# A change to a kernel

A Trainium2 kernel in Tile. Each change is traced through the code before it is run; then its result is given, and at the end why.

## The inputs

From the reference program:

~~~python
kernel_name = 'mk_sandwich_d1_jaxref_r8_2bfc5d'
~~~

The reference program's inputs, by name, type and shape:

~~~text
L0_attn_x: float32 [8, 512, 128]
L0_attn_wq: float32 [1, 128, 128]
L0_attn_wk: float32 [1, 128, 128]
L0_attn_wv: float32 [1, 128, 128]
L0_attn_wo: float32 [1, 128, 128]
L0_ffn_g1: float32 [128]
L0_ffn_g2: float32 [128]
L0_ffn_w_down: float32 [128, 64]
L0_ffn_wq: float32 [64, 64]
L0_ffn_wk: float32 [64, 64]
L0_ffn_wv: float32 [64, 64]
L0_ffn_w_up: float32 [64, 128]
L0_ffn_router_w: float32 [128, 8]
L0_ffn_w1: float32 [8, 128, 256]
L0_ffn_w2: float32 [8, 256, 128]
L0_ffn_w3: float32 [8, 128, 256]
~~~

## The kernel

This version passes the check below.

~~~python
from contextlib import ExitStack
import concourse.bass as bass
import concourse.tile as tile
from concourse import mybir
from concourse.masks import make_identity
from concourse._compat import with_exitstack
F32 = mybir.dt.float32
BF16 = mybir.dt.bfloat16
I32 = mybir.dt.int32
AF = mybir.ActivationFunctionType
ALU = mybir.AluOpType
AX = mybir.AxisListType
P = 128
EPS = 1e-5
NEG_BF = -(2.0**100)
@with_exitstack
def kernel_body(
    ctx: ExitStack,
    tc: tile.TileContext,
    x: bass.AP,
    a_wq: bass.AP,
    a_wk: bass.AP,
    a_wv: bass.AP,
    a_wo: bass.AP,
    g1: bass.AP,
    g2: bass.AP,
    w_down: bass.AP,
    f_wq: bass.AP,
    f_wk: bass.AP,
    f_wv: bass.AP,
    w_up: bass.AP,
    router_w: bass.AP,
    w1: bass.AP,
    w2: bass.AP,
    w3: bass.AP,
    rope_a: bass.AP,
    rope_f: bass.AP,
    out: bass.AP,
):
    nc = tc.nc
    B, T, D = x.shape
    NT = T // P
    L = w_down.shape[1]
    H, HD, HP = 16, 4, 32
    NG = H // 4
    HR, S9 = P // 2, 9 * HD
    SM = HR - 3
    E, _, F = w1.shape
    FC = F // P
    GB = B // 2
    GT = GB * NT
    const = ctx.enter_context(tc.tile_pool(name="const", bufs=1))
    keep = ctx.enter_context(tc.tile_pool(name="keep", bufs=1))
    work = ctx.enter_context(tc.tile_pool(name="work", bufs=2))
    deep = ctx.enter_context(tc.tile_pool(name="deep", bufs=4))
    stat = ctx.enter_context(tc.tile_pool(name="stat", bufs=2))
    dram = ctx.enter_context(tc.tile_pool(name="dram", bufs=1, space=bass.MemoryType.DRAM))
    psum = {}
    def banks(stack, **bufs):
        for name, n in bufs.items():
            psum[name] = stack.enter_context(
                tc.tile_pool(name=f"ps_{name}_{n}", bufs=n, space=bass.MemoryType.PSUM)
            )
    def wide(name):
        return psum["wide"].tile([P, 2, 512], F32, tag="wide", name=name)
    def bank(name):
        return psum["bank"].tile([P, 512], F32, tag="bank", name=name)
    x_all = keep.tile([P, B * NT, D], F32, name="x_all")
    for b in range(B):
        nc.sync.dma_start(
            out=x_all[:, b * NT : (b + 1) * NT, :],
            in_=x[b].rearrange("(t p) d -> p t d", p=P),
        )
        if b == 0:
            ropea = const.tile([P, 2, T], F32, name="ropea")
            nc.sync.dma_start(out=ropea, in_=rope_a)
    wqk = const.tile([P, 2, 2, D], F32, name="wqk")
    for i, w in enumerate((a_wq, a_wk)):
        nc.scalar.dma_start(out=wqk[:, i, 0, :], in_=w[0])
        nc.scalar.dma_start(out=wqk[:, i, 1, 0 : D // 2], in_=w[0][:, D // 2 : D])
        nc.scalar.dma_start(out=wqk[:, i, 1, D // 2 : D], in_=w[0][:, 0 : D // 2])
    wv = const.tile([P, D], F32, name="wv")
    nc.scalar.dma_start(out=wv, in_=a_wv[0])
    wo = const.tile([P, D], F32, name="wo")
    nc.scalar.dma_start(out=wo, in_=a_wo[0])
    w1s = const.tile([P, E, F], F32, name="w1s")
    w3s = const.tile([P, E, F], F32, name="w3s")
    w2s = const.tile([P, E, FC, D], F32, name="w2s")
    for s in range(2):
        es = slice(s * E // 2, (s + 1) * E // 2)
        nc.sync.dma_start(out=w1s[:, es, :], in_=w1[es].rearrange("e d f -> d e f"))
        nc.sync.dma_start(out=w3s[:, es, :], in_=w3[es].rearrange("e d f -> d e f"))
        nc.sync.dma_start(
            out=w2s[:, es, :, :], in_=w2[es].rearrange("e (c f) d -> f e c d", f=P)
        )
    ident = const.tile([P, P], F32, name="ident")
    make_identity(nc, ident)
    half = const.tile([P, 2 * GT], F32, name="half")
    nc.gpsimd.memset(half, -0.5)
    q_rows, k_rows = [], []
    for i in range(2):
        q_rows.append(keep.tile([P, H // 2, T], BF16, name=f"q_rows{i}"))
        rows = keep.tile([P, H // 2, T], BF16, name=f"k_rows{i}")
        k_rows.append(rows)
    vpads = []
    for i in range(NG):
        pad = keep.tile([P, NT, 4, HP], F32, name=f"vpad{i}")
        vpads.append(pad)
    def fill():
        for i, pad in enumerate(vpads):
            nc.gpsimd.memset(pad, 0.0)
            nc.gpsimd.memset(pad[:, :, :, i * 2 * HD + HD : i * 2 * HD + HD + 1], 1.0)
            yield
        fixed = const.tile([P // 2, 1, T], BF16, name="fixed")
        nc.gpsimd.memset(fixed[: P // 4], 1.0)
        nc.gpsimd.memset(fixed[P // 4 :], 0.0)
        for rows in k_rows:
            for h in range(2):
                at = h * HR + SM
                nc.sync.dma_start(
                    out=rows[at : at + 3], in_=fixed[:3].to_broadcast([3, H // 2, T])
                )
        for rows in q_rows + k_rows:
            for h in range(2):
                at = h * HR + S9
                nc.sync.dma_start(
                    out=rows[at : at + SM - S9],
                    in_=fixed[P // 4 : P // 4 + SM - S9].to_broadcast([SM - S9, H // 2, T]),
                )
        yield
    h_all = keep.tile([P, B * NT, D], F32, name="h_all")
    tT_all = keep.tile([P, B, T], F32, name="tT_all")
    gate_all = keep.tile([P, B * NT, E], F32, name="gate_all")
    def root(x, tag):
        n = x.shape[1]
        y = stat.tile([P, n], F32, tag=f"root_{tag}", name=f"root_{tag}")
        nc.gpsimd.tensor_tensor(y, x, half[:, :n], ALU.pow)
        return y
    def moments(src, n0, tag, n=NT):
        st = stat.tile([P, n, 6], F32, tag="bnst", name=f"bnst_{tag}_{n0}")
        mv = stat.tile([P, n, 2], F32, tag=f"mv_{tag}", name=f"mv_{tag}_{n0}")
        for i in range(n):
            nc.vector.bn_stats(st[:, i, :], src[:, n0 + i, :])
        for i in range(n):
            nc.vector.bn_aggr(mv[:, i, :], st[:, i, :])
        return mv
    def ln_stats(src, n0, tag, n=NT):
        mv = moments(src, n0, tag, n)
        ve = stat.tile([P, n], F32, tag="ve", name=f"ve_{tag}_{n0}")
        nc.vector.tensor_scalar(ve, mv[:, :, 1], EPS, None, ALU.add)
        return mv, root(ve, tag)
    def ln_apply(dst, src, st, i):
        mv, rstd = st
        nc.vector.tensor_scalar(
            dst, src, mv[:, i, 0:1], rstd[:, i : i + 1], ALU.subtract, ALU.mult
        )
    def transposed(src, name, rows=P):
        ps = bank(name)
        for t in range(NT):
            nc.tensor.transpose(ps[:rows, t * P : (t + 1) * P], src[:, t, :], ident)
        return ps
    wvo = const.tile([P, D], F32, name="wvo")
    def fuse_projections():
        ps = bank("wvo_ps")
        nc.tensor.transpose(ps[:, :P], wv, ident)
        wvT = work.tile([P, D], F32, tag="sq", name="wvT", bufs=1)
        nc.scalar.copy(wvT, ps[:, :P])
        ps = bank("wvo_ps2")
        nc.tensor.matmul(ps[:, :P], wvT, wo, start=True, stop=True)
        mean = stat.tile([P, 1], F32, tag="wvo_mean", name="wvo_mean", bufs=1)
        nc.vector.tensor_reduce(mean, ps[:, :P], AX.X, ALU.add)
        nc.vector.tensor_scalar(mean, mean, 1.0 / D, None, ALU.mult)
        nc.vector.tensor_scalar(wvo, ps[:, :P], mean, None, ALU.subtract)
    def minus_product(a, b, tag, name):
        d = stat.tile([P, b.shape[1]], F32, tag=tag, name=name)
        nc.gpsimd.tensor_tensor(d, a, b, ALU.mult)
        nc.gpsimd.tensor_scalar(d, d, -1.0, None, ALU.mult)
        return d
    x_stats, h_scale = {}, {}
    def stats_x(b):
        mv, rstd = ln_stats(x_all, b * NT, "x")
        x_stats[b] = minus_product(mv[:, :, 0], rstd, "shift_x", f"shift_x_{b}"), rstd
    class Wide:
        def __init__(self, b):
            self.b = b
            self.tiles = slice(b * NT, (b + 1) * NT)
            self.probs, self.roped = [], []
        def norm(self):
            b = self.b
            shift, rstd = x_stats.pop(b)
            self.xn = work.tile([P, NT, D], F32, tag="xn", name=f"xn_{b}")
            for t in range(NT):
                nc.scalar.activation(
                    self.xn[:, t, :],
                    x_all[:, b * NT + t, :],
                    AF.Identity,
                    bias=shift[:, t : t + 1],
                    scale=rstd[:, t : t + 1],
                )
        def turn(self):
            ps = transposed(self.xn, f"xnT_ps_{self.b}")
            self.xnT = work.tile([P, T], F32, tag="xnT", name=f"xnT_{self.b}")
            nc.scalar.copy(self.xnT, ps)
        def project(self, i):
            b = self.b
            pq = wide(f"pq_{b}_{i}")
            for s in range(2):
                nc.tensor.matmul(pq[:, s, :], wqk[:, i, s, :], self.xnT, start=True, stop=True)
            two = deep.tile([P, 2, T], F32, tag="pk", name=f"two_{b}_{i}", bufs=5)
            nc.vector.tensor_tensor(two, pq, ropea, ALU.mult)
            r = work.tile([P, T], F32, tag=f"roped{i}", name=f"roped_{b}_{i}", bufs=1)
            nc.gpsimd.tensor_tensor(r, two[:, 0, :], two[:, 1, :], ALU.add)
            self.roped.append(r)
        def values(self):
            pv = bank(f"pv_{self.b}")
            for t in range(NT):
                nc.tensor.matmul(
                    pv[:, t * P : (t + 1) * P],
                    self.xnT[:, t * P : (t + 1) * P],
                    wvo,
                    start=True,
                    stop=True,
                )
            self.v = work.tile([P, NT, D], F32, tag="v", name=f"v_{self.b}")
            nc.scalar.copy(self.v, pv.rearrange("p (t d) -> p t d", d=D))
        def scores(self, half):
            b = self.b
            q, k = self.roped
            if half == 0:
                self.sums = work.tile([P, NT], F32, tag="sums", name=f"sums_{b}")
            sc = wide(f"sc_{b}_{half}")
            for i in range(2):
                t = 2 * half + i
                n = (t + 1) * P
                nc.tensor.matmul(sc[:, i, :n], q[:, t * P : n], k[:, :n], start=True, stop=False)
                nc.tensor.matmul(sc[:, i, t * P : n], ident_bf, mask_a, start=False, stop=True)
            for i in range(2):
                t = 2 * half + i
                n = (t + 1) * P
                nmax = deep.tile([P, 1], F32, tag="nmax", name=f"nmax_{b}_{t}")
                nc.vector.tensor_reduce(nmax, sc[:, i, :n], AX.X, ALU.max, negate=True)
                p = deep.tile([P, T], F32, tag="p", name=f"p_{b}_{t}")
                nc.scalar.activation(
                    p[:, :n],
                    sc[:, i, :n],
                    AF.Exp,
                    bias=nmax,
                    accum_out=self.sums[:, t : t + 1],
                )
                self.probs.append(p)
        def turn_probs(self, *tiles):
            b = self.b
            if 0 in tiles:
                self.pT = work.tile([P, 10 * P], F32, tag="pT", name=f"pT_{b}", bufs=1)
            parts = [(t, j) for t in tiles for j in range(t + 1)]
            n, at = len(parts) * P, tiles[0] * (tiles[0] + 1) // 2 * P
            ps = bank(f"pT_ps_{b}_{tiles[0]}")
            for i, (t, j) in enumerate(parts):
                nc.tensor.transpose(
                    ps[:, i * P : (i + 1) * P], self.probs[t][:, j * P : (j + 1) * P], ident
                )
            nc.scalar.copy(self.pT[:, at : at + n], ps[:, :n])
        def weigh(self):
            self.pr = bank(f"pr_{self.b}")
            for t in range(NT):
                for j in range(t + 1):
                    at = (t * (t + 1) // 2 + j) * P
                    nc.tensor.matmul(
                        self.pr[:, t * P : (t + 1) * P],
                        self.pT[:, at : at + P],
                        self.v[:, j, :],
                        start=(j == 0),
                        stop=(j == t),
                    )
            self.rinv = work.tile([P, NT], F32, tag="rinv", name=f"rinv_{self.b}")
            nc.vector.reciprocal(self.rinv, self.sums)
            nc.vector.tensor_tensor(
                h_all[:, self.tiles, :],
                self.pr.rearrange("p (t d) -> p t d", d=D),
                self.rinv.unsqueeze(2).to_broadcast([P, NT, D]),
                ALU.mult,
            )
        def norm_result(self):
            self.r = ln_stats(h_all, self.b * NT, "r")[1]
        def add(self):
            n0 = self.b * NT
            for t in range(NT):
                nc.vector.scalar_tensor_tensor(
                    x_all[:, n0 + t, :],
                    h_all[:, n0 + t, :],
                    self.r[:, t : t + 1],
                    x_all[:, n0 + t, :],
                    ALU.mult,
                    ALU.add,
                )
        def close(self):
            self.norm_result()
            yield
            self.add()
            yield
            self.norm_sum()
            yield
        def norm_sum(self):
            b = self.b
            mv = moments(x_all, b * NT, "h")
            ve = stat.tile([P, 2 * NT], F32, tag="ve2", name=f"ve2_{b}")
            nc.vector.tensor_scalar(ve[:, :NT], mv[:, :, 1], EPS, None, ALU.add)
            nc.vector.tensor_scalar(ve[:, NT:], mv[:, :, 1], 1.0 + EPS, EPS**2, ALU.mult, ALU.add)
            kept = keep.tile([P, 2, 2 * NT], F32, name=f"h_scale_{b}")
            nc.gpsimd.tensor_tensor(kept[:, 0, :], ve, half[:, : 2 * NT], ALU.pow)
            for i in range(2):
                at = slice(i * NT, (i + 1) * NT)
                nc.gpsimd.tensor_tensor(kept[:, 1, at], mv[:, :, 0], kept[:, 0, at], ALU.mult)
            nc.gpsimd.tensor_scalar(kept[:, 1, :], kept[:, 1, :], -1.0, None, ALU.mult)
            h_scale[b] = kept
    batches = [Wide(b) for b in range(B)]
    with tc.manual_schedule():
        stats_x(0)
        batches[0].norm()
        stats_x(1)
    wdown = const.tile([P, L], F32, name="wdown")
    nc.gpsimd.dma_start(out=wdown, in_=w_down)
    wqkv = const.tile([L, 3, L], F32, name="wqkv")
    for i, w in enumerate((f_wq, f_wk, f_wv)):
        nc.gpsimd.dma_start(out=wqkv[:, i, :], in_=w)
    wup = const.tile([L, D], F32, name="wup")
    nc.gpsimd.dma_start(out=wup, in_=w_up)
    wr = const.tile([P, E], F32, name="wr")
    nc.gpsimd.dma_start(out=wr, in_=router_w)
    g1c = const.tile([P, 1], F32, name="g1c")
    nc.gpsimd.dma_start(out=g1c, in_=g1.rearrange("(p o) -> p o", o=1))
    g2c = const.tile([P, 1], F32, name="g2c")
    nc.gpsimd.dma_start(out=g2c, in_=g2.rearrange("(p o) -> p o", o=1))
    ropef = const.tile([P, NT, 2, HD], F32, name="ropef")
    nc.gpsimd.dma_start(out=ropef, in_=rope_f.rearrange("(t p) s d -> p t s d", p=P))
    ident_bf = const.tile([P, P], BF16, name="ident_bf")
    nc.vector.tensor_copy(ident_bf, ident)
    mask_a = const.tile([P, P], BF16, name="mask_a")
    nc.gpsimd.memset(mask_a, 0.0)
    nc.gpsimd.affine_select(
        out=mask_a,
        in_=mask_a,
        compare_op=ALU.is_ge,
        fill=NEG_BF,
        base=0,
        pattern=[[-1, P]],
        channel_multiplier=1,
    )
    def half_masks(name, sign):
        m = const.tile([P, 2, P], BF16, name=name)
        nc.gpsimd.memset(m, 0.0)
        for i in range(2):
            for h in range(2):
                at = m[i * HR : (i + 1) * HR, h, :]
                nc.gpsimd.affine_select(
                    out=at,
                    in_=at,
                    compare_op=ALU.is_ge,
                    fill=NEG_BF,
                    base=sign * HR * h,
                    pattern=[[-sign, P]],
                    channel_multiplier=sign,
                )
        return m
    mask_q = half_masks("mask_q", -1)
    mask_k = half_masks("mask_k", 1)
    order = const.tile([P, E], F32, name="order")
    for e in range(E):
        nc.gpsimd.memset(order[:, e : e + 1], float(E - e))
    def split(thirds, x, r):
        a, b, c = thirds
        nc.gpsimd.tensor_copy(a, x)
        nc.gpsimd.tensor_tensor(r, x, a, ALU.subtract)
        yield
        nc.gpsimd.tensor_copy(b, r)
        nc.gpsimd.tensor_tensor(c, r, b, ALU.subtract)
    made = {}
    def scaled(dst, b, t, i):
        nc.gpsimd.tensor_scalar(
            dst,
            x_all[:, b * NT + t, :],
            h_scale[b][:, 0, i + t : i + t + 1],
            h_scale[b][:, 1, i + t : i + t + 1],
            ALU.mult,
            ALU.add,
        )
    wg = const.tile([P, 3, L], F32, name="wg")
    wqk4 = const.tile([P, 2, 2, HD, H], F32, name="wqk4")
    rope4 = const.tile([P, 2, T], F32, name="rope4")
    def prepare():
        ps = bank("wdT_ps")
        nc.tensor.transpose(ps[:L, :P], wdown, ident)
        wdT = work.tile([L, D], F32, tag="cT", name="wdT", bufs=1)
        nc.scalar.copy(wdT, ps[:L, :P])
        yield
        ps = bank("wg_ps")
        nc.tensor.matmul(
            ps[:, : 3 * L], wdT, wqkv.rearrange("l a n -> l (a n)"), start=True, stop=True
        )
        nc.scalar.activation(
            wg.rearrange("p a n -> p (a n)"), ps[:, : 3 * L], AF.Copy, scale=g1c
        )
        yield
        for s in range(2):
            for i in range(2):
                for d in range(HD):
                    nc.gpsimd.tensor_copy(
                        wqk4[:, s, i, d, :].rearrange("p (g c) -> p c g", g=NG),
                        wg[:, i, :].rearrange("p (c g d) -> p c g d", g=NG, d=HD)[
                            :, :, :, d ^ s
                        ],
                    )
            yield
        wide4 = work.tile([P, NT * 2, P], F32, tag="two4", name="rope_wide", bufs=1)
        for i in range(2):
            nc.vector.tensor_copy(
                wide4[:, :, i * L : (i + 1) * L].rearrange("p n (d h) -> p n d h", h=H),
                ropef.rearrange("p t s d -> p (t s) d").unsqueeze(3).to_broadcast(
                    [P, NT * 2, HD, H]
                ),
            )
            yield
        for s in range(2):
            ps = transposed(wide4[:, s::2, :], f"rope_ps_{s}")
            nc.scalar.copy(rope4[:, s, :], ps)
            yield
    def queue(b):
        return nc.sync if b < 2 else nc.gpsimd
    def ffn_front(b):
        hs = work.tile([P, NT, D], F32, tag="hs", name=f"hs_{b}", bufs=1)
        for t in range(NT):
            scaled(hs[:, t, :], b, t, NT)
            if t % 2:
                yield
        yield
        ps = transposed(hs, f"hT_ps_{b}")
        hT = work.tile([P, T], F32, tag="hT", name=f"hT_{b}", bufs=1)
        nc.scalar.copy(hT, ps)
        yield
        yield
        pqk = wide(f"pqk_{b}")
        for s in range(2):
            nc.tensor.matmul(
                pqk[:, s, :],
                wqk4[:, s].rearrange("p i d h -> p (i d h)"),
                hT,
                start=True,
                stop=True,
            )
        two = work.tile([P, 2, T], F32, tag="two4", name=f"two4_{b}", bufs=1)
        nc.vector.tensor_tensor(two, pqk, rope4, ALU.mult)
        yield
        pv = bank(f"pvs_{b}")
        for t in range(NT):
            nc.tensor.matmul(
                pv[:, t * L : (t + 1) * L],
                hT[:, t * P : (t + 1) * P],
                wg[:, 2, :],
                start=True,
                stop=True,
            )
        vs = work.tile([P, NT, H, HD], F32, tag="vs", name=f"vs_{b}", bufs=3)
        nc.scalar.copy(vs, pv[:, : NT * L].rearrange("p (t h d) -> p t h d", h=H, d=HD))
        rot = work.tile([P, T], F32, tag="hs", name=f"rot_{b}", bufs=1)
        nc.gpsimd.tensor_tensor(rot, two[:, 0, :], two[:, 1, :], ALU.add)
        yield
        thirds = work.tile([P, 3, T], BF16, tag="thirds", name=f"thirds_{b}", bufs=1)
        left = work.tile([P, 2, T], F32, tag="two4", name=f"left_{b}", bufs=1)
        yield from split([thirds[:, i, :] for i in range(3)], rot, left[:, 0, :])
        q_dram = dram.tile([3, 3, HD, H, T], BF16, name=f"q_dram_{b}")
        k_dram = dram.tile([3, 3, HD, H, T], BF16, name=f"k_dram_{b}")
        for r in range(3):
            for dst, src in (
                (q_dram[r], thirds[:L, r : r + 1, :].to_broadcast([L, 3, T])),
                (k_dram[r], thirds[L:]),
            ):
                queue(b).dma_start(out=dst.rearrange("a d h t -> (d h) a t"), in_=src)
            yield
        made[b] = q_dram, k_dram, vs
    def load_rows(b):
        for rows, src in zip((q_rows[b % 2], k_rows[b % 2]), made[b][0:2]):
            halves = src.rearrange("r a d (p i) t -> i (r a d) p t", i=2)
            for i in range(2):
                queue(b).dma_start(out=rows[i * HR : i * HR + S9], in_=halves[i])
    class Unit:
        def __init__(self, n):
            self.b, self.g = divmod(n, NG)
            self.n = n
            self.name = f"{self.b}_{self.g}"
            self.q, self.k = q_rows[self.b % 2], k_rows[self.b % 2]
            self.p = {}
            self.sc = {}
        def values(self):
            nc.gpsimd.tensor_copy(
                vpads[self.g][:, :, :, self.g * 2 * HD : self.g * 2 * HD + HD],
                made[self.b][2][:, :, self.g :: NG, :],
            )
        def mask(self, out, which, i):
            at = slice(i * HR, (i + 1) * HR)
            for h in range(2):
                nc.tensor.matmul(
                    out[:, :, h * HR : (h + 1) * HR],
                    which[at, h, :],
                    ident_bf[at, at].unsqueeze(1).to_broadcast([HR, out.shape[1], HR]),
                    start=False,
                    stop=(h == 1),
                )
        def rowwise(self, parts):
            if parts == ((NT - 1, 0),):
                self.nm = work.tile([P, 2, 2, NT], F32, tag="nm", name=f"nm_{self.name}")
            sc = self.sc[parts] = wide(f"sm_{self.name}_{parts[0][0]}_{parts[0][1]}")
            c, ends = 0, []
            for t, pair in parts:
                n = (t + 1) * P
                for i in range(2):
                    at = slice(i * HR, i * HR + SM)
                    nc.tensor.matmul(
                        sc[:, i, c : c + n],
                        self.q[at, 2 * self.g + pair, t * P : n],
                        self.k[at, 2 * self.g + pair, :n],
                        start=(c == 0),
                        stop=False,
                    )
                c += n
                ends.append(c // P - 1)
            for i in range(2):
                blocks = sc[:, i, :].rearrange("p (c n) -> p c n", n=P)
                self.mask(blocks[:, ends[0] :: max(ends[-1] - ends[0], 1), :], mask_q, i)
        def highest(self, parts):
            sc = self.sc.pop(parts)
            c = 0
            if len({t for t, _ in parts}) == 1:
                parts = ((parts[0][0], tuple(pair for _, pair in parts)),)
            for t, pair in parts:
                pairs = pair if isinstance(pair, tuple) else (pair,)
                n, w = (t + 1) * P, len(pairs)
                nc.vector.tensor_reduce(
                    self.nm[:, :, pairs[0] : pairs[0] + w, t],
                    sc[:, :, c : c + w * n].rearrange("p i (c n) -> p i c n", n=n),
                    AX.X,
                    ALU.max,
                    negate=True,
                )
                c += w * n
        def lower(self):
            self.m3 = work.tile([P, 2, 3, 2, NT], BF16, tag="m3", name=f"m3_{self.name}")
            left = work.tile([P, 2, 2, NT], F32, tag="nmr", name=f"nmr_{self.name}")
            for _ in split([self.m3[:, :, k] for k in range(3)], self.nm, left):
                pass
        def turn_m(self):
            n = 2 * 3 * 2 * NT
            ps = psum["bank"].tile([P, 2, T], BF16, tag="bank", name=f"m3T_{self.name}_ps")
            nc.tensor.transpose(
                ps[:n, 0, :P], self.m3.rearrange("p i k c t -> p (i k c t)"), ident_bf
            )
            m3T = work.tile([n, P], BF16, tag="m3T", name=f"m3T_{self.name}")
            nc.scalar.copy(m3T, ps[:n, 0, :P])
            for i in range(2):
                for k in range(3):
                    at, row = (3 * i + k) * 2 * NT, i * HR + SM + k
                    nc.sync.dma_start(
                        out=self.q[row : row + 1, 2 * self.g : 2 * self.g + 2, :].rearrange(
                            "r p (t c) -> r (p t) c", c=P
                        ),
                        in_=m3T[at : at + 2 * NT, :],
                    )
        def columnwise(self, parts):
            sc = self.sc[parts] = wide(f"sT_{self.name}_{parts[0][0]}_{parts[0][1]}")
            c = 0
            for j, pair in parts:
                n = T - j * P
                for i in range(2):
                    at = slice(i * HR, (i + 1) * HR)
                    nc.tensor.matmul(
                        sc[:, i, c : c + n],
                        self.k[at, 2 * self.g + pair, j * P : (j + 1) * P],
                        self.q[at, 2 * self.g + pair, j * P :],
                        start=(c == 0),
                        stop=False,
                    )
                last = c
                c += n
            for i in range(2):
                blocks = sc[:, i, : last + P].rearrange("p (c n) -> p c n", n=P)
                self.mask(blocks[:, :: max(last // P, 1), :], mask_k, i)
        def weights(self, parts):
            sc = self.sc.pop(parts)
            p = deep.tile(
                [P, 2, T], F32, tag="pk", name=f"pk_{self.name}_{parts[0][0]}_{parts[0][1]}", bufs=5
            )
            c = 0
            for j, pair in parts:
                last, c = c, c + T - j * P
                self.p[j, pair] = p[:, :, last:c]
            nc.scalar.activation(p[:, :, :c], sc[:, :, :c], AF.Exp, scale=HD**-0.5)
        def weigh(self, j):
            if (self.g, j) == (0, 0):
                made[self.b] += (psum["po"].tile([P, T], F32, tag="po", name=f"po_{self.b}"),)
            po = made[self.b][3]
            for h in range(4):
                nc.tensor.matmul(
                    po[h * HP : (h + 1) * HP, j * P :],
                    vpads[self.g][:, j, h, :],
                    self.p[j, h // 2][:, h % 2, :],
                    start=(self.g == 0 and j == 0),
                    stop=(self.g == NG - 1 and j == 2),
                )
    def ffn_back(b):
        po = made.pop(b)[3]
        oT = work.tile([P, T], F32, tag="oT", name=f"foT_{b}", bufs=1)
        nc.scalar.copy(oT, po)
        return back_steps(b, oT)
    def back_steps(b, oT):
        for t in range(NT):
            scaled(h_all[:, b * NT + t, :], b, t, 0)
            if t % 2:
                yield
        pn = bank(f"pn_{b}")
        for t in range(NT):
            nc.tensor.transpose(pn[:, t * P : (t + 1) * P], oT[:, t * P : (t + 1) * P], ident)
        pn8 = pn.rearrange("p (n d) -> p n d", d=2 * HD)
        rinv = work.tile([P, NT * H], F32, tag="frinv", name=f"frinv_{b}")
        nc.vector.reciprocal(rinv, pn8[:, :, HD])
        o_nat = work.tile([P, NT, L], F32, tag="o_nat", name=f"o_nat_{b}", bufs=1)
        nc.vector.tensor_tensor(
            o_nat.rearrange("p t (h d) -> p (t h) d", d=HD),
            pn8[:, :, 0:HD],
            rinv.unsqueeze(2).to_broadcast([P, NT * H, HD]),
            ALU.mult,
        )
        yield
        ps = transposed(o_nat, f"onT_ps_{b}", rows=L)
        onT = work.tile([L, T], F32, tag="cT", name=f"onT_{b}", bufs=1)
        nc.scalar.copy(onT, ps[:L, :])
        yield
        pu = bank(f"pu_{b}")
        for t in range(NT):
            nc.tensor.matmul(
                pu[:, t * P : (t + 1) * P], onT[:, t * P : (t + 1) * P], wup, start=True, stop=True
            )
        n = slice(b * NT, (b + 1) * NT)
        nc.vector.tensor_tensor(
            h_all[:, n, :], h_all[:, n, :], pu.rearrange("p (t d) -> p t d", d=D), ALU.add
        )
        yield
        yield from normed(b)
    logits_all = keep.tile([P, B * NT, E], F32, name="logits_all")
    def normed(b):
        n = slice(b * NT, (b + 1) * NT)
        sq = work.tile([P, NT, D], F32, tag="hs", name=f"sq_{b}", bufs=1)
        nc.gpsimd.tensor_tensor(sq, h_all[:, n, :], h_all[:, n, :], ALU.mult)
        w = D // 2
        while w > 0:
            dst = sq[:, :, :w]
            if w == 1:
                ss = stat.tile([P, NT], F32, tag="ss", name=f"ss_{b}")
                dst = ss.unsqueeze(2)
            nc.gpsimd.tensor_tensor(dst, sq[:, :, :w], sq[:, :, w : 2 * w], ALU.add)
            w //= 2
        nc.gpsimd.tensor_scalar(ss, ss, 1.0 / D, EPS, ALU.mult, ALU.add)
        rs = root(ss, "t")
        yield
        yield
        ts = work.tile([P, NT, D], F32, tag="xn", name=f"ts_{b}")
        for t in range(NT):
            nc.gpsimd.tensor_scalar(
                ts[:, t, :], h_all[:, b * NT + t, :], rs[:, t : t + 1], None, ALU.mult
            )
            if t % 2:
                yield
        yield
        yield
        ps = transposed(ts, f"tT_ps_{b}")
        nc.scalar.activation(tT_all[:, b, :], ps, AF.Copy, scale=g2c)
        yield
        pl = bank(f"pl_{b}")
        for t in range(NT):
            nc.tensor.matmul(
                pl[:, t * E : (t + 1) * E],
                tT_all[:, b, t * P : (t + 1) * P],
                wr,
                start=True,
                stop=True,
            )
        nc.vector.tensor_copy(
            logits_all[:, n, :], pl[:, : NT * E].rearrange("p (t e) -> p t e", e=E)
        )
        yield
        if b % GB == GB - 1:
            later.append(route(b // GB))
    def route(gr):
        n0 = gr * GT
        logits = logits_all[:, n0 : n0 + GT, :]
        def tmp(tag):
            return work.tile([P, GT, E], F32, tag=tag, name=f"{tag}_{gr}", bufs=1)
        def one(tag):
            return work.tile([P, GT], F32, tag=tag, name=f"{tag}_{gr}")
        def spread(a):
            return a.unsqueeze(2).to_broadcast([P, GT, E])
        orders = order.unsqueeze(1).to_broadcast([P, GT, E])
        tt, red = nc.vector.tensor_tensor, nc.vector.tensor_reduce
        top = one("top")
        red(top, logits, AX.X, ALU.max)
        tt(logits, logits, spread(top), ALU.subtract)
        probs = tmp("probs")
        nc.scalar.activation(probs, logits, AF.Exp)
        yield
        total = one("total")
        red(total, probs, AX.X, ALU.add)
        rtotal = one("rtotal")
        nc.vector.reciprocal(rtotal, total)
        yield
        tt(probs, probs, spread(rtotal), ALU.mult)
        def first_of_largest(src, n):
            m, oh = one(f"m{n}"), tmp(f"oh{n}")
            found.extend((m, oh))
            red(m, src, AX.X, ALU.max)
            eq = tmp("eq")
            yield
            tt(eq, src, spread(m), ALU.is_equal)
            tt(eq, eq, orders, ALU.mult)
            yield
            f = one("f")
            red(f, eq, AX.X, ALU.max)
            tt(oh, eq, spread(f), ALU.is_equal)
            yield
        found = []
        yield from first_of_largest(probs, 1)
        rest = tmp("rest")
        nc.vector.scalar_tensor_tensor(rest, found[1], -2.0, probs, ALU.mult, ALU.add)
        yield from first_of_largest(rest, 2)
        m1, oh1, m2, oh2 = found
        tt(oh1, oh1, oh2, ALU.add)
        tt(oh1, oh1, probs, ALU.mult)
        yield
        tt(m1, m1, m2, ALU.add)
        rm = one("rm")
        nc.vector.reciprocal(rm, m1)
        tt(gate_all[:, n0 : n0 + GT, :], oh1, spread(rm), ALU.mult)
    def experts(b):
        def hidden(e):
            hid = deep.tile([P, FC, T], F32, tag="pk", name=f"hid_{b}_{e}", bufs=5)
            for c in range(FC):
                ph = wide(f"ph_{b}_{e}_{c}")
                for i, w in enumerate((w1s, w3s)):
                    nc.tensor.matmul(
                        ph[:, i, :],
                        w[:, e, c * P : (c + 1) * P],
                        tT_all[:, b, :],
                        start=True,
                        stop=True,
                    )
                sil = deep.tile([P, T], F32, tag="p", name=f"sil_{b}_{e}_{c}")
                nc.scalar.activation(sil, ph[:, 0, :], AF.Silu)
                nc.vector.tensor_tensor(hid[:, c, :], sil, ph[:, 1, :], ALU.mult)
            return hid
        def collect(e, hid):
            py = bank(f"py_{b}_{e}")
            for t in range(NT):
                for c in range(FC):
                    nc.tensor.matmul(
                        py[:, t * P : (t + 1) * P],
                        hid[:, c, t * P : (t + 1) * P],
                        w2s[:, e, c, :],
                        start=(c == 0),
                        stop=(c == FC - 1),
                    )
            for t in range(NT):
                n = b * NT + t
                nc.vector.scalar_tensor_tensor(
                    h_all[:, n, :],
                    py[:, t * P : (t + 1) * P],
                    gate_all[:, n, e : e + 1],
                    h_all[:, n, :],
                    ALU.mult,
                    ALU.add,
                )
        pending = None
        for e in range(E):
            hid = hidden(e)
            yield
            if pending is not None:
                collect(*pending)
                yield
            pending = (e, hid)
        collect(*pending)
    def finish(b):
        st = ln_stats(h_all, b * NT, "o", NT)
        y = work.tile([P, NT, D], F32, tag="xn", name=f"y_{b}")
        for t in range(NT):
            ln_apply(y[:, t, :], h_all[:, b * NT + t, :], st, t)
        nc.gpsimd.tensor_tensor(y, y, x_all[:, b * NT : (b + 1) * NT, :], ALU.add)
        nc.sync.dma_start(out=out[b].rearrange("(t p) d -> p t d", p=P), in_=y)
    fronts, backs, later = [], [], []
    def step(tasks):
        while tasks:
            try:
                next(tasks[0])
                return True
            except StopIteration:
                tasks.pop(0)
    def aside():
        turns[0] ^= 1
        a, b = (fronts, backs) if turns[0] else (backs, fronts)
        step(a) or step(b) or step(later)
    turns = [0]
    N = B * NG
    units = [Unit(n) for n in range(N)]
    def period(n):
        def of(i):
            return units[i] if 0 <= i < N else None
        before, u, nxt, v = of(n - 1), of(n), of(n + 1), of(n + 2)
        if u and u.g == 1 and u.b + 2 < B:
            fronts.append(ffn_front(u.b + 2))
        def both(rows, unit, parts):
            if v:
                v.rowwise(rows)
            if unit:
                unit.columnwise(parts)
            if v:
                v.highest(rows)
            if unit:
                unit.weights(parts)
        both(((3, 0),), before, ((2, 0), (2, 1)))
        if before:
            before.weigh(1)
        yield
        both(((3, 1),), None, None)
        if before:
            before.weigh(3)
        if nxt:
            nxt.turn_m()
        yield
        both(((2, 0), (0, 0)), u, ((0, 0),))
        if before:
            before.weigh(2)
            if before.g == NG - 1:
                backs.append(ffn_back(before.b))
        if u and u.g == 0 and 0 < u.b < B - 1:
            load_rows(u.b + 1)
        yield
        both(((2, 1), (0, 1)), u, ((0, 1),))
        yield
        both(((1, 0), (1, 1)), u, ((1, 0), (3, 0)))
        if v:
            v.lower()
            v.values()
        yield
        if u:
            u.columnwise(((1, 1), (3, 1)))
            u.weights(((1, 1), (3, 1)))
        yield
        if u:
            u.weigh(0)
        yield
    def wide_attention():
        for b in range(B + 1):
            u = batches[b] if b < B else None
            nxt = batches[b + 1] if b + 1 < B else None
            v = batches[b - 1] if b > 0 else None
            w = batches[b - 2] if 0 <= b - 2 < CLOSED else None
            if nxt:
                nxt.norm()
            if w:
                w.norm_result()
            if u:
                u.project(0)
            if v:
                v.turn_probs(0, 1)
            if u:
                u.project(1)
            yield
            if b == 0:
                fuse_projections()
            if v:
                v.turn_probs(2)
                v.turn_probs(3)
            if w:
                w.add()
            if u:
                u.values()
            if w:
                w.norm_sum()
            yield
            if v:
                v.weigh()
            if b + 2 < B:
                stats_x(b + 2)
            if nxt:
                nxt.turn()
            if u:
                u.scores(0)
            yield
            if u:
                u.scores(1)
            yield
    def front_and_rows(b):
        yield from ffn_front(b)
        yield
        load_rows(b)
    CLOSED = 3
    setup = [prepare(), fill()]
    first = [front_and_rows(0)]
    units_begin = [period(-2), period(-1)]
    begun = period(0)
    with tc.manual_schedule():
        banks(ctx, wide=3)
        with ExitStack() as stage:
            banks(stage, bank=2)
            batches[0].turn()
            fronts.append(front_and_rows(1))
            for i, _ in enumerate(wide_attention()):
                b = i // 4
                if b < 3:
                    step(setup)
                    step(setup)
                elif b < 5:
                    step(first)
                    step(first)
                else:
                    step(first)
                    step(fronts)
                    if b > 5 or i % 4 > 1:
                        step(units_begin)
            for _ in range(6):
                step(fronts)
                step(units_begin) or next(begun)
    closes = [batches[b].close() for b in range(CLOSED, B)]
    banks(ctx, bank=1, po=1)
    with tc.manual_schedule():
        for n in range(N + 1):
            for _ in period(n) if n else begun:
                aside()
            step(closes)
        for _ in experts(0):
            aside()
        while fronts or backs or later:
            aside()
    for b in range(1, B):
        for _ in experts(b):
            pass
        finish(b - 1)
    finish(B - 1)
_INS = [
    "L0_attn_x",
    "L0_attn_wq",
    "L0_attn_wk",
    "L0_attn_wv",
    "L0_attn_wo",
    "L0_ffn_g1",
    "L0_ffn_g2",
    "L0_ffn_w_down",
    "L0_ffn_wq",
    "L0_ffn_wk",
    "L0_ffn_wv",
    "L0_ffn_w_up",
    "L0_ffn_router_w",
    "L0_ffn_w1",
    "L0_ffn_w2",
    "L0_ffn_w3",
]
_OUTS = [((8, 512, 128), "float32")]
def _tables(length, width, head):
    import numpy as np
    f = np.float32
    pos = np.arange(length, dtype=f)
    half = width // 2
    freq = np.power(f(10000.0), -np.arange(half, dtype=f) / f(half)).astype(f)
    rad = (freq[:, None] * pos[None, :]).astype(f)
    cos, sin = np.cos(rad), np.sin(rad)
    mult = f(width ** (-0.5))
    rope_a = np.stack([np.concatenate([cos, cos]), np.concatenate([-sin, sin])], axis=1) * mult
    inv = (f(1.0) / np.power(f(10000.0), np.arange(0, head, 2, dtype=f) / f(head))).astype(f)
    ang = (pos[:, None] * inv[None, :]).astype(f)
    cos, sin = np.repeat(np.cos(ang), 2, axis=1), np.repeat(np.sin(ang), 2, axis=1)
    sin[:, 0::2] *= -1
    rope_f = np.stack([cos, sin], axis=1)
    return np.ascontiguousarray(rope_a, dtype=f), np.ascontiguousarray(rope_f, dtype=f)
def kernel(**inputs):
    import numpy as _np
    import concourse.bacc as _bacc
    import concourse.tile as _tile
    from concourse import mybir as _mybir
    from concourse.bass_utils import run_bass_kernel_spmd as _run
    nc = _bacc.Bacc("TRN2", target_bir_lowering=False, num_devices=1)
    arrays, args = {}, []
    _, length, width = inputs["L0_attn_x"].shape
    rope_a, rope_f = _tables(length, width, inputs["L0_ffn_wq"].shape[0] // 16)
    given = [(name, inputs[name]) for name in _INS] + [("rope_a", rope_a), ("rope_f", rope_f)]
    for name, value in given:
        a = _np.ascontiguousarray(value)
        arrays[f"in_{name}_dram"] = a
        args.append(nc.dram_tensor(f"in_{name}_dram", a.shape, _mybir.dt.from_np(a.dtype), kind="ExternalInput").ap())
    for i, (shape, dtype) in enumerate(_OUTS):
        dt = _mybir.dt.from_np(_np.dtype(dtype))
        args.append(nc.dram_tensor(f"out_{i}_dram", shape, dt, kind="ExternalOutput").ap())
    with _tile.TileContext(nc) as tc:
        kernel_body(tc, *args)
    r = _run(nc, [arrays], core_ids=[0])
    got = tuple(r.results[0][f"out_{i}_dram"] for i in range(len(_OUTS)))
    return got[0]
~~~

## The check

Each version is built for the chip and then run in the instruction-level simulator with its race detector on. The run must end, and the outputs must be finite and agree with the reference within bounds. A version can fail by a data race, a semaphore race, a deadlock, NaN or inf, wrong values, a read of memory that it has not written, or a refusal by the build. The simulator fills memory that was never written with NaN and refuses most reads of bytes that still belong to an earlier tile. Tile gives a tile its slot at its first write; tiles of one tag take their slots in the order in which the code first writes them, while other ready work may be reordered; a deadlock over slots is found when the kernel is built. The race detector takes semaphore waits and drains, with what follows from them, as order. Queue order serves between TensorE's matmuls and transposes, except in the row-tile case below; on another engine it does not order a compute instruction's write after an earlier compute instruction's read, whatever the distance. It also counts as data races, when nothing orders them, two engines on one PSUM bank and 32-partition quadrant, reads included; two matmuls from different row tiles of one tiling mode into one bank and quadrant; and two Pool instructions in which different Q7 cores both read or both write the same 16 partitions, the cores being counted from each operand's start partition. A wait on an engine's compute instruction covers its earlier compute instructions. Most reads of SBUF or PSUM bytes last written under another tensor's name are refused, padding included.

## Change 1, to the kernel above

~~~diff
--- before.py
+++ after.py
@@ -756,7 +756,12 @@
             return hid
         def collect(e, hid):
             py = bank(f"py_{b}_{e}")
+            end = py
+            if (b, e) == (B - 1, E - 1):
+                end = psum["po"].tile([P, T], F32, tag="po", name="py_end")
             for t in range(NT):
+                if t == NT // 2:
+                    py, before = end, py
                 for c in range(FC):
                     nc.tensor.matmul(
                         py[:, t * P : (t + 1) * P],
@@ -769,7 +774,7 @@
                 n = b * NT + t
                 nc.vector.scalar_tensor_tensor(
                     h_all[:, n, :],
-                    py[:, t * P : (t + 1) * P],
+                    (before if t < NT // 2 else py)[:, t * P : (t + 1) * P],
                     gate_all[:, n, e : e + 1],
                     h_all[:, n, :],
                     ALU.mult,
@@ -825,13 +830,14 @@
         if before:
             before.weigh(1)
         yield
-        both(((3, 1),), None, None)
+        both(((3, 1),), u, ((0, 0),))
+        if nxt:
+            nxt.turn_m()
+        yield
         if before:
             before.weigh(3)
-        if nxt:
-            nxt.turn_m()
-        yield
-        both(((2, 0), (0, 0)), u, ((0, 0),))
+        yield
+        both(((2, 0), (0, 0)), u, ((0, 1),))
         if before:
             before.weigh(2)
             if before.g == NG - 1:
@@ -839,16 +845,12 @@
         if u and u.g == 0 and 0 < u.b < B - 1:
             load_rows(u.b + 1)
         yield
-        both(((2, 1), (0, 1)), u, ((0, 1),))
-        yield
-        both(((1, 0), (1, 1)), u, ((1, 0), (3, 0)))
+        both(((2, 1), (0, 1)), u, ((1, 0), (3, 0)))
+        yield
+        both(((1, 0), (1, 1)), u, ((1, 1), (3, 1)))
         if v:
             v.lower()
             v.values()
-        yield
-        if u:
-            u.columnwise(((1, 1), (3, 1)))
-            u.weights(((1, 1), (3, 1)))
         yield
         if u:
             u.weigh(0)
@@ -928,10 +930,14 @@
     closes = [batches[b].close() for b in range(CLOSED, B)]
     banks(ctx, bank=1, po=1)
     with tc.manual_schedule():
-        for n in range(N + 1):
+        for n in range(N):
             for _ in period(n) if n else begun:
                 aside()
             step(closes)
+        rest = period(N)
+        for _ in range(4):
+            next(rest)
+            aside()
         for _ in experts(0):
             aside()
         while fronts or backs or later:
@@ -940,7 +946,17 @@
         for _ in experts(b):
             pass
         finish(b - 1)
-    finish(B - 1)
+    NH = NT // 2
+    y = work.tile([P, NT, D], F32, tag="xn", name="y_end")
+    for i, engine in enumerate((nc.gpsimd, nc.vector)):
+        n0, at = (B - 1) * NT + i * NH, slice(i * NH, (i + 1) * NH)
+        st = ln_stats(h_all, n0, "o", NH)
+        for t in range(NH):
+            ln_apply(y[:, i * NH + t, :], h_all[:, n0 + t, :], st, t)
+        engine.tensor_tensor(y[:, at, :], y[:, at, :], x_all[:, n0 : n0 + NH, :], ALU.add)
+        nc.sync.dma_start(
+            out=out[B - 1].rearrange("(t p) d -> p t d", p=P)[:, at, :], in_=y[:, at, :]
+        )
 _INS = [
     "L0_attn_x",
     "L0_attn_wq",
~~~

### Trace

**Step 1. Hunks in order.**
- `collect`: for `(B-1, E-1)` it adds a `po`-tag PSUM tile `py_end` for token tiles 2 and 3. `before` holds the old `py`.
- `period`, first hunk: `u.columnwise((0,0))` moves into section 2 beside rows (3,1). `weigh(3)` gets its own section, and `((2,0),(0,0))` pairs with (0,1). This touches tags `wide` and `pk`.
- `period`, second hunk: the column parts shift up one section, the lone (1,1),(3,1) section goes, and `lower`/`values` stay with the last rows. `ffn_back` and `load_rows` now sit before the fourth yield, where they sat before the third.
- Unit loop: `range(N)`, then four sections of `period(N)`, with no final `step(closes)`.
- Tail: `finish(B-1)` becomes two halves with `y_end` (tag `xn`), stats of width 2, and GpSimd and Vector adds.

**Step 2. `collect`.** With NT=4, at t=2 `py, before = end, py` takes the right side first, so `before` is the bank tile and `py` the end tile. Otherwise both are one tile. Matmuls t=2,3 write columns 256..511 of `py_end` and the Vector reads take the same columns. Each group opens with `start=(c == 0)` and closes before the next opens. The `po` slot is free once `nc.scalar.copy(oT, po)` of batch 7 is done, and that line runs eagerly inside `ffn_back`. PSUM stays 6+1+1 banks. This closes.

**Step 3. Parts and `pk` slots.** Row parts are still (3,0); (3,1); (2,0)(0,0); (2,1)(0,1); (1,0)(1,1). Column parts are (0,0); (0,1); (1,0)(3,0); (1,1)(3,1), with (2,0)(2,1) in the next period. That is five `pk` tiles per unit against bufs=5. Tile (0,0) of unit n reuses the slot of unit n-1's (0,0), last read by `weigh(0)` at the end of period n-1. The third tile reuses (1,0)(3,0), last read by `weigh(3)` in section 3, before its section 5. This holds for the first, middle and last unit.

**Step 4. m rows and value pads.** `nxt.turn_m()` in period n fills rows SM..SM+2 for unit n+1, whose first `columnwise` is in section 2 of period n+1. `lower` for that unit ran in period n-1. `values` for unit n+2 overwrites the pad last read by unit n-2, whose `weigh(2)` ran in period n-1. Both close.

**Step 5. Yields and the start.** Old sections: seven yields. New: after `weigh(1)`, `turn_m`, `weigh(3)`, `load_rows`, (2,1)(0,1), `lower`, `weigh(0)`; also seven. `wide_attention` yields 36 times. `units_begin` is stepped for i=22,23 and i=24..35, so 14 times, exactly both periods. The six trailing rounds therefore call `next(begun)` six times, and `weigh(0)`, which needs `psum["po"]`, stays for after `banks(ctx, bank=1, po=1)`. One aside follows the seventh yield.

**Step 6. Tags shared between fronts and backs.** `ffn_front` allocates `hs_` with `tag="hs"`, bufs=1, and keeps it over yields; `normed` allocates `sq_` with the same tag. Can `sq` now land inside a front's live range?

Front pieces:
- F1 writes hs tiles 0,1.
- F2 writes tiles 2,3.
- F3 is empty.
- F4 runs `transposed(hs, ...)`, the last read.
- F7 writes `rot` (same tag) and F8 reads it.

Back pieces:
- K1 and K2 are `scaled`.
- K3 is `pn`/`o_nat`.
- K4 is `onT`.
- K5 is `pu` and the add.
- K6 is `sq` with its whole halving loop.

**Step 7. The aside count by hand.** Number the asides c=1,2,...; `turns[0] ^= 1` from 0 makes odd c try fronts first and even c try backs first. The leftover of `begun` takes c=1. Period n, section s, has c = 1 + 7(n-1) + s. `front_and_rows(1)` had up to 22 steps before this and is gone.

Front 2 is appended in period 1 and runs alone from c=2 for eleven yields, then is popped. Fronts are empty by period 4.

Back 0 is appended when `before.g == NG - 1`, so at n=4.
- Old place, section 3, c=25: K1..K5 at c=25..29. Front 3 is appended at the start of period 5. c=30 is even, so backs go first and K6 runs there. F1 follows at c=31. `sq_0` is finished before `hs_3` is written.
- New place, section 4, c=26: K1..K4 at c=26..29. Front 3 is appended, since u is unit 5 with g=1 and b+2=3. c=30 takes K5, c=31 takes F1, c=32 takes K6.

**Step 8. Consequence.** At c=31 `scaled(hs[:, t, :], b, t, NT)` gives `hs_3` the only `hs` slot. At c=32 `nc.gpsimd.tensor_tensor(sq, h_all..., ALU.mult)` is the first write of `sq_0` and must wait for the release of `hs_3`. That release needs F2's two writes and F4's transposes, all emitted later under `manual_schedule()`. F2's writes are also GpSimd instructions behind the `sq` write in the fixed order. The wait feeds on itself. Under `manual_schedule()` the GpSimd instructions keep the written order, so the later writes cannot pass the blocked one.

Does any other buffer rescue it? `work.tile([P, NT, D], F32, tag="hs", name=f"sq_{b}", bufs=1)` and the front's own line both say bufs=1. Nothing does.

**Step 9. Remaining places.** `period(N)` driven four times reaches `weigh(2)` and the last `ffn_back`. `closes` needs 15 yields and gets 32 steps. In the tail, names `bnst_o_28` and `bnst_o_30` are new, `st` is indexed 0..1 in each half, and both halves of `y_end` are written before their DMA reads them. Those operands are legal SBUF ones on both engines, all starting at partition 0.

**Step 10. Weighing.** The arithmetic, PSUM use and tail hold up. The one-aside delay of `ffn_back` moves K6 from before F1 to after it for the first back, with a single `hs` slot and a fixed order. It comes from the construction order itself, so it does not depend on timing, and the build should meet it before anything is simulated. The forecast is a deadlock over slots.

Verdict before the run: it deadlocks (chance of passing: 4 in 100).

### Result

The version deadlocked.

~~~text
DeadlockException: Deadlock detected!
Tile sq_0_2288 (needed by I-2289, InstTensorTensor from kernel.py::651) is waiting for a slot of tag 'hs' of pool 'work' (bufs=1); all of that tag's slots are held by hs_3_2281.
If the tiles on a line above must be live at the same time, raise bufs= for their tag or give some of them another tag.
  line 1013, in kernel: with _tile.TileContext(nc) as tc:
~~~

## Trying a fix

Steps 7 and 8 found it: the one-section delay of `ffn_back` lets `hs_3_2281` take the single 'hs' slot at c=31 before `sq_0_2288`, needed by I-2289, at c=32. A repair must put K6 back at c=30, by closing `po` in section 3.

~~~diff
--- before.py
+++ after.py
@@ -837,10 +837,9 @@
         if before:
             before.weigh(3)
-        yield
-        both(((2, 0), (0, 0)), u, ((0, 1),))
-        if before:
             before.weigh(2)
             if before.g == NG - 1:
                 backs.append(ffn_back(before.b))
+        yield
+        both(((2, 0), (0, 0)), u, ((0, 1),))
         if u and u.g == 0 and 0 < u.b < B - 1:
             load_rows(u.b + 1)
~~~

K1 falls at c=25 and K6 at c=30, before F1 at c=31. Batches repeat every 28 asides, so the parity holds for each. `weigh(2)` needs only the weights of section 1 and still follows `weigh(3)`; seven yields remain, and `period(N)` appends the last back in its third section. Later `load_rows` and the split tail are the remaining risks, since the deadlock hid their simulation. Chance of passing: 88 in 100.

The patched version passed the check.

The run confirms that the patched order builds and computes correctly, with `load_rows` later and the tail split; it was not run on a chip. The patch cures the fault. It gives up `weigh(2)` beside the rows of `((2, 0), (0, 0))`. "must put K6 back at c=30" is too strong: a slot apart from `hs` for `sq` would also break this wait, given room in SBUF. The tiles of tag `hs` still rely on the count of asides.

## Why change 1 failed

One slot under a fixed order needs every access of one tile emitted before the first write of the next if that access is on the same engine as that write or waits for work behind it. That follows from `bufs=1` on the three `hs` lines (`hs`, `rot` and `sq`) and from `manual_schedule()`. The passing kernel met it by the count of asides alone: its append in section 3 of period 4 ran the first six pieces of `ffn_back(0)` at c=25 to 30. The last of these both writes and last reads `sq_0`.

On a chip. The build stops while the instructions are being ordered, so no program exists and nothing reaches a chip.

The trace in hindsight. The forecast was right, and steps 7 and 8 decided it; the recount agrees. Step 9 is false in one detail: "names `bnst_o_28` and `bnst_o_30` are new". The passing `finish(B - 1)` already made `bnst_o_28`, since (8-1)*4 = 28; only `bnst_o_30` is new. It does not affect the verdict. The first result left steps 2 to 4 and the tail of step 9 unsettled, as the build stopped first. The patched version keeps the new `collect`, the column parts and the tail, and passes with them; it differs in running `weigh(2)` and `ffn_back` one section earlier than the change did. No second fault showed.

To carry over. When a change moves the point at which an interleaved generator is appended under `manual_schedule()`, or the number of its turns, recount the turns of all generators that share a tag. Check that no tile is first written while as many earlier tiles as the tag has slots still have accesses to come; with bufs=1, one such tile is enough.
